# A change to a kernel

A Trainium2 kernel in Tile for eight cores. Each change is traced through the code before it is run; then its result is given, and at the end why.

## The inputs

From the reference program:

~~~python
kernel_name = 'mk_cond_resid_d1_seqx_r4_46257e'
~~~

The reference program's inputs, by name, type and shape, before any split over the cores:

~~~text
x: bfloat16 [8, 256, 256]
cond_256: bfloat16 [8, 64]
L0_cond_Wq: bfloat16 [256, 256]
L0_cond_Wk: bfloat16 [256, 256]
L0_cond_Wv: bfloat16 [256, 256]
L0_cond_Wo: bfloat16 [256, 256]
L0_cond_g1w: bfloat16 [256, 64]
L0_cond_g1b: bfloat16 [256]
L0_cond_b1w: bfloat16 [256, 64]
L0_cond_b1b: bfloat16 [256]
L0_cond_g2w: bfloat16 [256, 64]
L0_cond_g2b: bfloat16 [256]
L0_cond_b2w: bfloat16 [256, 64]
L0_cond_b2b: bfloat16 [256]
L0_cond_gate_w: bfloat16 [1024, 256]
L0_cond_hid_w: bfloat16 [1024, 256]
L0_cond_out_w: bfloat16 [256, 1024]
~~~

## The kernel

This version passes the check below.

~~~python
from concourse import mybir, masks
from concourse.libnrt import (
    PhysicalAddress,
    get_dma_mask_from_physical,
    logical_to_physical_core_id,
)
BF = mybir.dt.bfloat16
F32 = mybir.dt.float32
ACT = mybir.ActivationFunctionType
ALU = mybir.AluOpType
AX = mybir.AxisListType
ALL = ("core_a", "core_b", "hbm")
W = "L0_cond_"
def input_shard_spec():
    return {"x": (ALL, None, None), "cond_256": (ALL, None)}
def kernel(tc, ins, outs):
    nc = tc.nc
    out = outs[0]
    groups = [list(range(8))]
    from contextlib import ExitStack
    with ExitStack() as st:
        pool = st.enter_context(tc.sbuf_pool(name="sb", bufs=1))
        ppool = st.enter_context(tc.sbuf_pool(name="pp", bufs=3))
        psS = st.enter_context(tc.psum_pool(name="psS", bufs=2))
        psO = st.enter_context(tc.psum_pool(name="psO", bufs=1))
        psW = st.enter_context(tc.psum_pool(name="psW", bufs=2))
        def T(shape, dt, name):
            return pool.tile(shape, dt, name=name)
        ident = T([128, 128], BF, "ident")
        masks.make_identity(nc, ident[:])
        x = T([128, 2, 256], BF, "x")
        nc.sync.dma_start(out=x[:], in_=ins["x"][0].rearrange("(c p) d -> p c d", p=128))
        wn = {}
        for k in ("Wq", "Wk", "Wv", "Wo"):
            wn[k] = T([128, 2, 256], BF, "n" + k)
            nc.sync.dma_start(out=wn[k][:], in_=ins[W + k].rearrange("(c p) d -> p c d", p=128))
        for k in ("gate_w", "hid_w"):
            wn[k] = T([128, 8, 256], BF, "n" + k)
            nc.sync.dma_start(out=wn[k][:], in_=ins[W + k].rearrange("(c p) d -> p c d", p=128))
        wn["out_w"] = T([128, 2, 1024], BF, "nout_w")
        nc.sync.dma_start(
            out=wn["out_w"][:], in_=ins[W + "out_w"].rearrange("(c p) d -> p c d", p=128)
        )
        tb = T([128, 64], BF, "tb")
        nc.scalar.dma_start(out=tb[:], in_=ins["cond_256"].broadcast_to([128, 64]))
        cw = T([128, 4, 2, 64], BF, "cw")
        cb = T([8, 128], BF, "cb")
        for i, k in enumerate(("g1", "b1", "g2", "b2")):
            eng = nc.scalar if i < 2 else nc.gpsimd
            eng.dma_start(out=cw[:, i], in_=ins[W + k + "w"].rearrange("(c p) t -> p c t", p=128))
            nc.gpsimd.dma_start(
                out=cb[2 * i : 2 * i + 2, :], in_=ins[W + k + "b"].rearrange("(c p) -> c p", p=128)
            )
        cprod = T([128, 8, 64], F32, "cprod")
        nc.vector.tensor_tensor(
            cprod[:],
            cw[:].rearrange("p a c t -> p (a c) t"),
            tb[:].unsqueeze(1).broadcast_to([128, 8, 64]),
            ALU.mult,
        )
        csum = T([128, 8], F32, "csum")
        nc.vector.tensor_reduce(csum[:], cprod[:], AX.X, ALU.add)
        cbp = psW.tile([128, 8], BF, name="wk", tag="wk")
        nc.tensor.transpose(cbp[:], cb[:], ident[:8, :8])
        cond = T([128, 4, 2], F32, "cond")
        nc.vector.tensor_tensor(cond[:].rearrange("p a c -> p (a c)"), csum[:], cbp[:], ALU.add)
        eps = T([128, 1], F32, "eps")
        nc.vector.memset(eps[:], 1e-6)
        def norm_T(src, srcs_bf, gi, tagn):
            ss = T([128, 2], F32, "ss" + tagn)
            sq = T([128, 2, 256], F32, "sq" + tagn)
            for c in range(2):
                nc.scalar.activation(sq[:, c], src[:, c], ACT.Square, accum_out=ss[:, c : c + 1])
            ln = T([128, 2], F32, "ln" + tagn)
            nc.scalar.activation(ln[:], ss[:], ACT.Ln, scale=1.0 / 256, bias=eps[:])
            rstd = T([128, 2], F32, "rstd" + tagn)
            nc.scalar.activation(rstd[:], ln[:], ACT.Exp, scale=-0.5)
            xh = T([128, 2, 256], BF, "xh" + tagn)
            xT = T([128, 2, 256], BF, "xT" + tagn)
            for c in range(2):
                nc.vector.tensor_scalar(xh[:, c], src[:, c], rstd[:, c : c + 1], None, ALU.mult)
            for d in range(2):
                ps = psW.tile([128, 256], BF, name="wk", tag="wk")
                for c in range(2):
                    nc.tensor.transpose(
                        ps[:, c * 128 : (c + 1) * 128], xh[:, c, d * 128 : (d + 1) * 128], ident[:]
                    )
                nc.vector.tensor_scalar(
                    xT[:, d], ps[:], cond[:, gi, d : d + 1], cond[:, gi + 1, d : d + 1], ALU.mult, ALU.add
                )
            return xT
        wT = {}
        def trans_w(k, padded=False):
            w = wn[k]
            for cc in range(2):
                ps = psW.tile([128, 256], BF, name="wk", tag="wk")
                for oc in range(2):
                    nc.tensor.transpose(
                        ps[:, oc * 128 : (oc + 1) * 128], w[:, oc, cc * 128 : (cc + 1) * 128], ident[:]
                    )
                if padded:
                    nc.vector.tensor_copy(
                        wT[k][:, cc, :, 0:16], ps[:].rearrange("p (h d) -> p h d", d=16)
                    )
                else:
                    nc.vector.tensor_copy(wT[k][:, cc], ps[:])
        for k in ("Wq", "Wk"):
            wT[k] = T([128, 2, 16, 32], BF, "t" + k)
            nc.gpsimd.memset(wT[k][:], 0.0)
        for k in ("Wv", "Wo"):
            wT[k] = T([128, 2, 256], BF, "t" + k)
        vaug = T([128, 2, 16, 17], BF, "vaug")
        nc.gpsimd.memset(vaug[:, :, :, 16:17], 1.0)
        xT = norm_T(x, None, 0, "1")
        trans_w("Wq", True)
        trans_w("Wk", True)
        trans_w("Wv")
        qk = {}
        for k in ("Wq", "Wk"):
            qk[k] = T([128, 4, 256], BF, "qk" + k)
            ps = psS.tile([128, 4, 256], F32, name="S", tag="S")
            for g in range(4):
                for cc in range(2):
                    nc.tensor.matmul(
                        ps[:, g],
                        wT[k][:, cc].rearrange("p h d -> p (h d)")[:, g * 128 : (g + 1) * 128],
                        xT[:, cc],
                        start=cc == 0,
                        stop=cc == 1,
                    )
            if k == "Wq":
                nc.vector.tensor_copy(qk[k][:], ps[:])
            else:
                nc.scalar.copy(qk[k][:], ps[:])
        ps = psW.tile([128, 2, 256], F32, name="wk", tag="wk")
        for mc in range(2):
            for cc in range(2):
                nc.tensor.matmul(
                    ps[:, mc], xT[:, cc, mc * 128 : (mc + 1) * 128], wT["Wv"][:, cc], start=cc == 0, stop=cc == 1
                )
        nc.vector.tensor_copy(
            vaug[:, :, :, 0:16], ps[:].rearrange("p m (h d) -> p m h d", d=16)
        )
        O = [psO.tile([128, 16, 17], F32, name=f"O{lc}") for lc in range(2)]
        qT, kT = qk["Wq"], qk["Wk"]
        for pr in range(8):
            S = psS.tile([128, 2, 2, 256], F32, name="S", tag="S")
            for mc in range(2):
                for i in range(2):
                    h = 2 * pr + i
                    g, j = h // 4, h % 4
                    nc.tensor.matmul(
                        S[:, i, mc],
                        kT[32 * j : 32 * j + 16, g, mc * 128 : (mc + 1) * 128],
                        qT[32 * j : 32 * j + 16, g],
                        start=True,
                        stop=True,
                    )
            P = ppool.tile([128, 2, 2, 256], BF, name="P")
            nc.scalar.activation(P[:], S[:], ACT.Exp, scale=0.25)
            for i in range(2):
                h = 2 * pr + i
                for lc in range(2):
                    for mc in range(2):
                        nc.tensor.matmul(
                            O[lc][:, h],
                            P[:, i, mc, lc * 128 : (lc + 1) * 128],
                            vaug[:, mc, h],
                            start=mc == 0,
                            stop=mc == 1,
                        )
        trans_w("Wo")
        gT = T([128, 2, 1024], BF, "gT")
        hT = T([128, 2, 1024], BF, "hT")
        for k, dst in (("gate_w", gT), ("hid_w", hT)):
            for d in range(2):
                ps = psW.tile([128, 1024], BF, name="wk", tag="wk")
                for hc in range(8):
                    nc.tensor.transpose(
                        ps[:, hc * 128 : (hc + 1) * 128], wn[k][:, hc, d * 128 : (d + 1) * 128], ident[:]
                    )
                nc.vector.tensor_copy(dst[:, d], ps[:])
        oT = T([128, 8, 256], BF, "owT")
        for hh in range(2):
            ps = psW.tile([128, 4, 256], BF, name="wk", tag="wk")
            for q in range(4):
                for oc in range(2):
                    hc = hh * 4 + q
                    nc.tensor.transpose(
                        ps[:, q, oc * 128 : (oc + 1) * 128],
                        wn["out_w"][:, oc, hc * 128 : (hc + 1) * 128],
                        ident[:],
                    )
            nc.vector.tensor_copy(oT[:, hh * 4 : hh * 4 + 4], ps[:])
        on = T([128, 2, 16, 16], BF, "on")
        rz = T([128, 2, 16], F32, "rz")
        for lc in range(2):
            nc.vector.reciprocal(rz[:, lc], O[lc][:, :, 16])
            nc.vector.tensor_tensor(
                on[:, lc], O[lc][:, :, 0:16], rz[:, lc].unsqueeze(2).broadcast_to([128, 16, 16]), ALU.mult
            )
        onT = T([128, 2, 256], BF, "onT")
        for d in range(2):
            ps = psW.tile([128, 256], BF, name="wk", tag="wk")
            for lc in range(2):
                nc.tensor.transpose(
                    ps[:, lc * 128 : (lc + 1) * 128],
                    on[:, lc].rearrange("p h d -> p (h d)")[:, d * 128 : (d + 1) * 128],
                    ident[:],
                )
            nc.vector.tensor_copy(onT[:, d], ps[:])
        x1 = T([128, 2, 256], F32, "x1")
        xx = T([128, 2, 256], F32, "xx")
        ps = psW.tile([128, 2, 256], F32, name="wk", tag="wk")
        for lc in range(2):
            for d in range(2):
                nc.tensor.matmul(
                    ps[:, lc], onT[:, d, lc * 128 : (lc + 1) * 128], wT["Wo"][:, d], start=d == 0, stop=d == 1
                )
        nc.vector.tensor_tensor(x1[:], ps[:], x[:], ALU.add)
        nc.gpsimd.tensor_tensor(xx[:], x1[:], x[:], ALU.add)
        x2T = norm_T(x1, None, 2, "2")
        act = T([128, 8, 256], BF, "act")
        Y = [psO.tile([128, 256], F32, name=f"Y{lc}", tag=f"O{lc}") for lc in range(2)]
        for q in range(4):
            gh = psS.tile([128, 2, 2, 256], F32, name="S", tag="S")
            for i, wt in enumerate((gT, hT)):
                for j in range(2):
                    hc = q * 2 + j
                    for d in range(2):
                        nc.tensor.matmul(
                            gh[:, i, j], wt[:, d, hc * 128 : (hc + 1) * 128], x2T[:, d], start=d == 0, stop=d == 1
                        )
            sg = ppool.tile([128, 2, 256], BF, name="sg")
            nc.scalar.activation(sg[:], gh[:, 0], ACT.Silu)
            nc.vector.tensor_tensor(act[:, 2 * q : 2 * q + 2], gh[:, 1], sg[:], ALU.mult)
        for lc in range(2):
            for hc in range(8):
                nc.tensor.matmul(
                    Y[lc][:], act[:, hc, lc * 128 : (lc + 1) * 128], oT[:, hc], start=hc == 0, stop=hc == 7
                )
        y = T([128, 2, 256], BF, "y")
        for lc in range(2):
            nc.vector.tensor_tensor(y[:, lc], Y[lc][:], xx[:, lc], ALU.add)
        recv = T([128, 8, 2, 256], BF, "recv")
        with tc.collective(replica_groups=groups, shared_outs=[recv[:]], sems=1) as cc:
            (arr,) = cc.sems
            for arm in tc.SwitchCoreId([mybir.EngineType.Pool, mybir.EngineType.SP, mybir.EngineType.Activation]):
                rank = arm.logical % 8
                base = arm.logical - rank
                dst = logical_to_physical_core_id(base, arm.node_id_4, trn_type="TRN2")
                total = 0
                if rank == 0:
                    cc.wait_entry_barrier(synchronizes=[recv[:]])
                for r in range(1, 8):
                    src = logical_to_physical_core_id(base + r, arm.node_id_4, trn_type="TRN2")
                    mask = get_dma_mask_from_physical(src, dst)
                    total += bin(mask).count("1")
                    if r == rank:
                        pa = PhysicalAddress.from_phys(dst, node_id=arm.node_id_4)
                        cc.remote_dma(
                            recv[:, r],
                            y[:],
                            remote_sem=arr,
                            pid=pa.pnc,
                            routing_id=pa.rid,
                            dma_engine_mask=mask,
                        )
                if rank == 0:
                    nc.scalar.dma_start(out=out[0].rearrange("(c p) d -> p c d", p=128), in_=y[:])
                    cc.wait_inc(arr, total, acquire=[recv[:]])
                    nc.sync.dma_start(
                        out=out[1:8].rearrange("b (c p) d -> p b c d", p=128), in_=recv[:, 1:8]
                    )
~~~

## The check

Each version is built for the chip and then run in the instruction-level simulator with its race detector on. The run must end, and the outputs must be finite and agree with the reference within bounds. A version can fail by a data race, a semaphore race, a deadlock, NaN or inf, wrong values, a read of memory that it has not written, or a refusal by the build. The simulator fills memory that was never written with NaN and refuses most reads of bytes that still belong to an earlier tile. Tile gives a tile its slot at its first write; tiles of one tag take their slots in the order in which the code first writes them, while other ready work may be reordered; a deadlock over slots is found when the kernel is built. The race detector takes semaphore waits and drains, with what follows from them, as order. Queue order serves between TensorE's matmuls and transposes, except in the row-tile case below; on another engine it does not order a compute instruction's write after an earlier compute instruction's read, whatever the distance. It also counts as data races, when nothing orders them, two engines on one PSUM bank and 32-partition quadrant, reads included; two matmuls from different row tiles of one tiling mode into one bank and quadrant; and two Pool instructions in which different Q7 cores both read or both write the same 16 partitions, the cores being counted from each operand's start partition. A wait on an engine's compute instruction covers its earlier compute instructions. Most reads of SBUF or PSUM bytes last written under another tensor's name are refused, padding included.

## Change 1, to the kernel above

~~~diff
--- before.py
+++ after.py
@@ -1,3 +1,4 @@
+from contextlib import ExitStack
 from concourse import mybir, masks
 from concourse.libnrt import (
     PhysicalAddress,
@@ -9,266 +10,360 @@
 ACT = mybir.ActivationFunctionType
 ALU = mybir.AluOpType
 AX = mybir.AxisListType
+ET = mybir.EngineType
 ALL = ("core_a", "core_b", "hbm")
 W = "L0_cond_"
 def input_shard_spec():
     return {"x": (ALL, None, None), "cond_256": (ALL, None)}
 def kernel(tc, ins, outs):
+    with ExitStack() as st:
+        st.enter_context(
+            tc.manual_schedule(engines={ET.PE, ET.Activation, ET.DVE, ET.Pool, ET.SP})
+        )
+        body(tc, ins, outs, st)
+def body(tc, ins, outs, st):
     nc = tc.nc
     out = outs[0]
-    groups = [list(range(8))]
-    from contextlib import ExitStack
-    with ExitStack() as st:
-        pool = st.enter_context(tc.sbuf_pool(name="sb", bufs=1))
-        ppool = st.enter_context(tc.sbuf_pool(name="pp", bufs=3))
-        psS = st.enter_context(tc.psum_pool(name="psS", bufs=2))
-        psO = st.enter_context(tc.psum_pool(name="psO", bufs=1))
-        psW = st.enter_context(tc.psum_pool(name="psW", bufs=2))
-        def T(shape, dt, name):
-            return pool.tile(shape, dt, name=name)
-        ident = T([128, 128], BF, "ident")
-        masks.make_identity(nc, ident[:])
-        x = T([128, 2, 256], BF, "x")
-        nc.sync.dma_start(out=x[:], in_=ins["x"][0].rearrange("(c p) d -> p c d", p=128))
-        wn = {}
-        for k in ("Wq", "Wk", "Wv", "Wo"):
-            wn[k] = T([128, 2, 256], BF, "n" + k)
-            nc.sync.dma_start(out=wn[k][:], in_=ins[W + k].rearrange("(c p) d -> p c d", p=128))
-        for k in ("gate_w", "hid_w"):
-            wn[k] = T([128, 8, 256], BF, "n" + k)
-            nc.sync.dma_start(out=wn[k][:], in_=ins[W + k].rearrange("(c p) d -> p c d", p=128))
-        wn["out_w"] = T([128, 2, 1024], BF, "nout_w")
-        nc.sync.dma_start(
-            out=wn["out_w"][:], in_=ins[W + "out_w"].rearrange("(c p) d -> p c d", p=128)
-        )
-        tb = T([128, 64], BF, "tb")
-        nc.scalar.dma_start(out=tb[:], in_=ins["cond_256"].broadcast_to([128, 64]))
-        cw = T([128, 4, 2, 64], BF, "cw")
-        cb = T([8, 128], BF, "cb")
-        for i, k in enumerate(("g1", "b1", "g2", "b2")):
-            eng = nc.scalar if i < 2 else nc.gpsimd
-            eng.dma_start(out=cw[:, i], in_=ins[W + k + "w"].rearrange("(c p) t -> p c t", p=128))
-            nc.gpsimd.dma_start(
-                out=cb[2 * i : 2 * i + 2, :], in_=ins[W + k + "b"].rearrange("(c p) -> c p", p=128)
-            )
-        cprod = T([128, 8, 64], F32, "cprod")
+    pool = st.enter_context(tc.sbuf_pool(name="sb", bufs=1))
+    ppool = st.enter_context(tc.sbuf_pool(name="pp", bufs=3))
+    psS = st.enter_context(tc.psum_pool(name="psS", bufs=2))
+    psO = st.enter_context(tc.psum_pool(name="psO", bufs=1))
+    psW = st.enter_context(tc.psum_pool(name="psW", bufs=2))
+    def T(shape, dt, name):
+        return pool.tile(shape, dt, name=name)
+    x = T([128, 2, 256], BF, "x")
+    nc.sync.dma_start(out=x[:], in_=ins["x"][0].rearrange("(c p) d -> p c d", p=128))
+    cw = T([128, 4, 2, 64], BF, "cw")
+    tb = T([128, 64], BF, "tb")
+    cb = T([8, 128], BF, "cb")
+    def load_cw(eng, i, k):
+        eng.dma_start(out=cw[:, i], in_=ins[W + k + "w"].rearrange("(c p) t -> p c t", p=128))
+    def load_cb(eng, i, k):
+        eng.dma_start(out=cb[2 * i : 2 * i + 2, :], in_=ins[W + k + "b"].rearrange("(c p) -> c p", p=128))
+    wn = {}
+    def load_w(eng, k):
+        r, c = ins[W + k].shape
+        wn[k] = T([128, r // 128, c], BF, "n" + k)
+        eng.dma_start(out=wn[k][:], in_=ins[W + k].rearrange("(c p) d -> p c d", p=128))
+    load_cw(nc.sync, 0, "g1")
+    nc.sync.dma_start(out=tb[:], in_=ins["cond_256"].broadcast_to([128, 64]))
+    load_w(nc.sync, "Wq")
+    load_cw(nc.sync, 1, "b1")
+    load_w(nc.sync, "Wk")
+    load_w(nc.sync, "Wv")
+    load_w(nc.sync, "gate_w")
+    load_w(nc.sync, "Wo")
+    load_w(nc.sync, "hid_w")
+    load_cw(nc.sync, 2, "g2")
+    load_cw(nc.sync, 3, "b2")
+    load_w(nc.sync, "out_w")
+    nc.scalar.preload_act_table_set("exp_and_others")
+    wz = T([128, 512], BF, "wz")
+    nc.vector.memset(wz[:], 0.0)
+    ident = T([128, 128], BF, "ident")
+    nc.vector.memset(ident[:], 0.0)
+    masks.make_identity(nc, ident[:], nomemset=True)
+    load_cb(nc.gpsimd, 0, "g1")
+    load_cb(nc.gpsimd, 1, "b1")
+    vaug = T([128, 2, 16, 17], BF, "vaug")
+    nc.vector.memset(vaug[:, :, :, 16:17], 1.0)
+    par = T([128, 2], F32, "par")
+    nc.vector.tensor_reduce(
+        par[:], ident[:].rearrange("p (j e i) -> p e j i", e=2, i=16), AX.XY, ALU.add
+    )
+    wps = psS.tile([128, 1024], F32, name="S", tag="S")
+    for i in range(7):
+        nc.tensor.matmul(wps[:, 0:512], wz[:, 0:128], wz[:], start=True, stop=True)
+    sq = T([128, 2, 256], BF, "sq")
+    def mean_sq(dst, src, eng):
+        if eng is nc.scalar:
+            nc.scalar.activation(sq[:, 0], src, ACT.Square, scale=1.0 / 16, accum_out=dst)
+        else:
+            nc.vector.scalar_tensor_tensor(sq[:, 1], src, 1.0 / 256, src, ALU.mult, ALU.mult, accum_out=dst)
+    nhalf = T([128, 2], F32, "nhalf")
+    nc.vector.memset(nhalf[:], -0.5)
+    def inv_root(dst, m):
+        nc.vector.tensor_scalar(m, m, 1e-6, None, ALU.add)
+        nc.gpsimd.tensor_tensor(dst, m, nhalf[:, 0 : dst.shape[1]], ALU.pow)
+    cprod = T([128, 4, 2, 64], F32, "cprod")
+    csum = T([128, 4, 2], F32, "csum")
+    cond = T([128, 4, 2], F32, "cond")
+    def cond_mul(i, n):
         nc.vector.tensor_tensor(
-            cprod[:],
-            cw[:].rearrange("p a c t -> p (a c) t"),
-            tb[:].unsqueeze(1).broadcast_to([128, 8, 64]),
+            cprod[:, i : i + n].rearrange("p a c t -> p (a c) t"),
+            cw[:, i : i + n].rearrange("p a c t -> p (a c) t"),
+            tb[:].unsqueeze(1).broadcast_to([128, 2 * n, 64]),
             ALU.mult,
         )
-        csum = T([128, 8], F32, "csum")
-        nc.vector.tensor_reduce(csum[:], cprod[:], AX.X, ALU.add)
-        cbp = psW.tile([128, 8], BF, name="wk", tag="wk")
-        nc.tensor.transpose(cbp[:], cb[:], ident[:8, :8])
-        cond = T([128, 4, 2], F32, "cond")
-        nc.vector.tensor_tensor(cond[:].rearrange("p a c -> p (a c)"), csum[:], cbp[:], ALU.add)
-        eps = T([128, 1], F32, "eps")
-        nc.vector.memset(eps[:], 1e-6)
-        def norm_T(src, srcs_bf, gi, tagn):
-            ss = T([128, 2], F32, "ss" + tagn)
-            sq = T([128, 2, 256], F32, "sq" + tagn)
-            for c in range(2):
-                nc.scalar.activation(sq[:, c], src[:, c], ACT.Square, accum_out=ss[:, c : c + 1])
-            ln = T([128, 2], F32, "ln" + tagn)
-            nc.scalar.activation(ln[:], ss[:], ACT.Ln, scale=1.0 / 256, bias=eps[:])
-            rstd = T([128, 2], F32, "rstd" + tagn)
-            nc.scalar.activation(rstd[:], ln[:], ACT.Exp, scale=-0.5)
-            xh = T([128, 2, 256], BF, "xh" + tagn)
-            xT = T([128, 2, 256], BF, "xT" + tagn)
-            for c in range(2):
-                nc.vector.tensor_scalar(xh[:, c], src[:, c], rstd[:, c : c + 1], None, ALU.mult)
+        nc.vector.tensor_reduce(csum[:, i : i + n], cprod[:, i : i + n], AX.X, ALU.add)
+    def cond_fin(i, n, cbp):
+        nc.vector.tensor_tensor(
+            cond[:, i : i + n].rearrange("p a c -> p (a c)"),
+            csum[:, i : i + n].rearrange("p a c -> p (a c)"),
+            cbp[:, 0 : 2 * n],
+            ALU.add,
+        )
+    ms = T([128, 2], F32, "ms")
+    rstd = T([128, 2], F32, "rstd")
+    mean_sq(ms[:, 0:1], x[:, 0], nc.scalar)
+    mean_sq(ms[:, 1:2], x[:, 1], nc.vector)
+    inv_root(rstd[:], ms[:])
+    load_cb(nc.gpsimd, 2, "g2")
+    load_cb(nc.gpsimd, 3, "b2")
+    cond_mul(0, 1)
+    xh = T([128, 2, 256], BF, "xh")
+    for c in range(2):
+        nc.vector.tensor_scalar(xh[:, c], x[:, c], rstd[:, c : c + 1], None, ALU.mult)
+    wT = {}
+    for k in ("Wq", "Wk", "Wv", "Wo"):
+        wT[k] = T([128, 2, 256], BF, "t" + k)
+    def trans_w(k, evac):
+        ps = psW.tile([128, 2, 256], BF, name="wk", tag="wk")
+        for c in range(2):
+            for o in range(2):
+                nc.tensor.transpose(
+                    ps[:, c, o * 128 : (o + 1) * 128], wn[k][:, o, c * 128 : (c + 1) * 128], ident[:]
+                )
+        evac(wT[k][:], ps[:])
+    trans_w("Wq", nc.scalar.copy)
+    cbp = psO.tile([128, 8], BF, name="cbp", tag="O0")
+    nc.tensor.transpose(cbp[:, 0:4], cb[0:4, :], ident[:4, :4])
+    xps = psW.tile([128, 2, 256], BF, name="wk", tag="wk")
+    for c in range(2):
+        for d in range(2):
+            nc.tensor.transpose(
+                xps[:, d, c * 128 : (c + 1) * 128], xh[:, c, d * 128 : (d + 1) * 128], ident[:]
+            )
+    cond_mul(1, 1)
+    cond_fin(0, 2, cbp)
+    xT = T([128, 2, 256], BF, "xT")
+    nc.vector.tensor_scalar(xT[:, 0], xps[:, 0], cond[:, 0, 0:1], cond[:, 1, 0:1], ALU.mult, ALU.add)
+    nc.scalar.activation(xT[:, 1], xps[:, 1], ACT.Identity, bias=cond[:, 1, 1:2], scale=cond[:, 0, 1:2])
+    trans_w("Wk", nc.vector.tensor_copy)
+    qT = T([128, 2, 256], BF, "qT")
+    kT = T([128, 2, 2, 256], BF, "kT")
+    pq = psS.tile([128, 2, 2, 256], F32, name="S", tag="S")
+    for c in range(2):
+        for i, k in enumerate(("Wq", "Wk")):
+            for cc in range(2):
+                nc.tensor.matmul(
+                    pq[:, c, i], wT[k][:, cc, c * 128 : (c + 1) * 128], xT[:, cc], start=cc == 0, stop=cc == 1
+                )
+    nc.vector.tensor_copy(qT[:, 0], pq[:, 0, 0])
+    nc.scalar.mul(kT[:, 0, 0], pq[:, 0, 1], par[:, 0:1])
+    nc.scalar.mul(kT[:, 1, 0], pq[:, 0, 1], par[:, 1:2])
+    nc.vector.tensor_copy(qT[:, 1], pq[:, 1, 0])
+    nc.vector.tensor_scalar(kT[:, 0, 1], pq[:, 1, 1], par[:, 0:1], None, ALU.mult)
+    nc.vector.tensor_scalar(kT[:, 1, 1], pq[:, 1, 1], par[:, 1:2], None, ALU.mult)
+    O = [psO.tile([128, 16, 17], F32, name=f"O{lc}", tag=f"O{lc}") for lc in range(2)]
+    S, P = {}, {}
+    def scores(s):
+        lc, c, e = s // 4, s // 2 % 2, s % 2
+        S[s] = psS.tile([128, 4, 2, 128], F32, name="S", tag="S")
+        for mc in range(2):
+            for j in range(4):
+                nc.tensor.matmul(
+                    S[s][:, j, mc],
+                    kT[32 * j : 32 * j + 32, e, c, mc * 128 : (mc + 1) * 128],
+                    qT[32 * j : 32 * j + 32, c, lc * 128 : (lc + 1) * 128],
+                    start=True,
+                    stop=True,
+                )
+    def expo(s):
+        P[s] = ppool.tile([128, 4, 2, 128], BF, name="P")
+        nc.scalar.activation(P[s][:], S[s][:], ACT.Exp, scale=0.25)
+    def pv(s):
+        lc, c, e = s // 4, s // 2 % 2, s % 2
+        for j in range(4):
+            h = 8 * c + 2 * j + e
+            for mc in range(2):
+                nc.tensor.matmul(O[lc][:, h], P[s][:, j, mc], vaug[:, mc, h], start=mc == 0, stop=mc == 1)
+    gT = T([128, 2, 1024], BF, "gT")
+    hT = T([128, 2, 1024], BF, "hT")
+    oT = T([128, 8, 256], BF, "owT")
+    def trans_gh(k, d):
+        ps = psW.tile([128, 1024], BF, name="wk", tag="wk")
+        for hc in range(8):
+            nc.tensor.transpose(
+                ps[:, hc * 128 : (hc + 1) * 128], wn[k][:, hc, d * 128 : (d + 1) * 128], ident[:]
+            )
+        nc.vector.tensor_copy((gT if k == "gate_w" else hT)[:, d], ps[:])
+    def trans_o(hh):
+        ps = psW.tile([128, 4, 256], BF, name="wk", tag="wk")
+        for q in range(4):
+            for oc in range(2):
+                hc = hh * 4 + q
+                nc.tensor.transpose(
+                    ps[:, q, oc * 128 : (oc + 1) * 128], wn["out_w"][:, oc, hc * 128 : (hc + 1) * 128], ident[:]
+                )
+        nc.vector.tensor_copy(oT[:, hh * 4 : hh * 4 + 4], ps[:])
+    on = T([128, 2, 16, 16], BF, "on")
+    rz = T([128, 2, 16], F32, "rz")
+    onT = T([128, 2, 2, 128], BF, "onT")
+    ms2 = T([128, 2], F32, "ms2")
+    rstd2 = T([128, 2], F32, "rstd2")
+    xh2 = T([128, 2, 256], BF, "xh2")
+    x2T = T([128, 2, 2, 128], BF, "x2T")
+    X1 = {}
+    def chain_on(lc):
+        nc.vector.reciprocal(rz[:, lc], O[lc][:, :, 16])
+        nc.vector.tensor_tensor(
+            on[:, lc], O[lc][:, :, 0:16], rz[:, lc].unsqueeze(2).broadcast_to([128, 16, 16]), ALU.mult
+        )
+    def chain_ont(lc):
+        ps = psW.tile([128, 2, 128], BF, name="wk", tag="wk")
+        for d in range(2):
+            nc.tensor.transpose(
+                ps[:, d], on[:, lc].rearrange("p h d -> p (h d)")[:, d * 128 : (d + 1) * 128], ident[:]
+            )
+        nc.vector.tensor_copy(onT[:, lc], ps[:])
+    def chain_x1(lc):
+        X1[lc] = psO.tile([128, 256], F32, name="X1", tag=f"O{lc}")
+        nc.tensor.matmul(X1[lc][:], ident[:], x[:, lc], start=True, stop=False)
+        for d in range(2):
+            nc.tensor.matmul(X1[lc][:], onT[:, lc, d], wT["Wo"][:, d], start=False, stop=d == 1)
+    def chain_ms(lc):
+        mean_sq(ms2[:, lc : lc + 1], X1[lc][:], nc.scalar)
+        inv_root(rstd2[:, lc : lc + 1], ms2[:, lc : lc + 1])
+    def chain_xh(lc):
+        nc.vector.tensor_scalar(xh2[:, lc], X1[lc][:], rstd2[:, lc : lc + 1], None, ALU.mult)
+    def chain_xt(lc):
+        ps = psW.tile([128, 2, 128], BF, name="wk", tag="wk")
+        for d in range(2):
+            nc.tensor.transpose(ps[:, d], xh2[:, lc, d * 128 : (d + 1) * 128], ident[:])
+        nc.vector.tensor_scalar(
+            x2T[:, lc, 0], ps[:, 0], cond[:, 2, 0:1], cond[:, 3, 0:1], ALU.mult, ALU.add
+        )
+        if lc:
+            nc.scalar.activation(
+                x2T[:, lc, 1], ps[:, 1], ACT.Identity, bias=cond[:, 3, 1:2], scale=cond[:, 2, 1:2]
+            )
+        else:
+            nc.vector.tensor_scalar(
+                x2T[:, lc, 1], ps[:, 1], cond[:, 2, 1:2], cond[:, 3, 1:2], ALU.mult, ALU.add
+            )
+    act = T([128, 2, 8, 128], BF, "act")
+    y = [T([128, 256], BF, f"y{lc}") for lc in range(2)]
+    GH = {}
+    def ffn_mm(lc, q, i):
+        if i == 0:
+            GH[lc, q] = psS.tile([128, 2, 4, 128], F32, name="S", tag="S")
+        for j in range(4):
+            hc = q * 4 + j
             for d in range(2):
-                ps = psW.tile([128, 256], BF, name="wk", tag="wk")
-                for c in range(2):
-                    nc.tensor.transpose(
-                        ps[:, c * 128 : (c + 1) * 128], xh[:, c, d * 128 : (d + 1) * 128], ident[:]
-                    )
-                nc.vector.tensor_scalar(
-                    xT[:, d], ps[:], cond[:, gi, d : d + 1], cond[:, gi + 1, d : d + 1], ALU.mult, ALU.add
-                )
-            return xT
-        wT = {}
-        def trans_w(k, padded=False):
-            w = wn[k]
-            for cc in range(2):
-                ps = psW.tile([128, 256], BF, name="wk", tag="wk")
-                for oc in range(2):
-                    nc.tensor.transpose(
-                        ps[:, oc * 128 : (oc + 1) * 128], w[:, oc, cc * 128 : (cc + 1) * 128], ident[:]
-                    )
-                if padded:
-                    nc.vector.tensor_copy(
-                        wT[k][:, cc, :, 0:16], ps[:].rearrange("p (h d) -> p h d", d=16)
+                nc.tensor.matmul(
+                    GH[lc, q][:, i, j],
+                    (gT, hT)[i][:, d, hc * 128 : (hc + 1) * 128],
+                    x2T[:, lc, d],
+                    start=d == 0,
+                    stop=d == 1,
+                )
+    def ffn_act(lc, q):
+        sg = ppool.tile([128, 4, 128], BF, name="sg")
+        nc.scalar.activation(sg[:], GH[lc, q][:, 0], ACT.Silu)
+        nc.vector.tensor_tensor(act[:, lc, 4 * q : 4 * q + 4], GH[lc, q][:, 1], sg[:], ALU.mult)
+    def ffn_x(lc):
+        nc.tensor.matmul(X1[lc][:], ident[:], x[:, lc], start=False, stop=False)
+    def ffn_out(lc, q):
+        for hc in range(4 * q, 4 * q + 4):
+            nc.tensor.matmul(X1[lc][:], act[:, lc, hc], oT[:, hc], start=False, stop=hc == 7)
+        if q == 1:
+            (nc.vector.tensor_copy if lc else nc.scalar.copy)(y[lc][:], X1[lc][:])
+    scores(0)
+    scores(1)
+    trans_w("Wv", nc.vector.tensor_copy)
+    vps = psW.tile([128, 2, 256], F32, name="wk", tag="wk")
+    for mc in range(2):
+        for cc in range(2):
+            nc.tensor.matmul(
+                vps[:, mc], xT[:, cc, mc * 128 : (mc + 1) * 128], wT["Wv"][:, cc], start=cc == 0, stop=cc == 1
+            )
+    nc.vector.tensor_copy(vaug[:, :, :, 0:16], vps[:].rearrange("p m (h d) -> p m h d", d=16))
+    def step(s):
+        expo(s)
+        if s + 2 < 8:
+            scores(s + 2)
+        pv(s)
+    step(0)
+    trans_gh("gate_w", 0)
+    step(1)
+    trans_gh("gate_w", 1)
+    step(2)
+    trans_w("Wo", nc.vector.tensor_copy)
+    trans_gh("hid_w", 0)
+    step(3)
+    chain_on(0)
+    trans_gh("hid_w", 1)
+    step(4)
+    chain_ont(0)
+    chain_x1(0)
+    nc.tensor.transpose(cbp2 := psW.tile([128, 8], BF, name="wk", tag="wk")[:], cb[:], ident[:8, :8])
+    cond_mul(2, 2)
+    cond_fin(2, 2, cbp2[:, 4:8])
+    trans_o(0)
+    step(5)
+    chain_ms(0)
+    chain_xh(0)
+    trans_o(1)
+    step(6)
+    chain_xt(0)
+    step(7)
+    nc.scalar.preload_act_table_set("silu_and_others")
+    chain_on(1)
+    ffn_mm(0, 0, 0)
+    ffn_mm(0, 0, 1)
+    chain_ont(1)
+    chain_x1(1)
+    chain_ms(1)
+    ffn_act(0, 0)
+    ffn_mm(0, 1, 0)
+    ffn_mm(0, 1, 1)
+    ffn_x(0)
+    chain_xh(1)
+    ffn_out(0, 0)
+    chain_xt(1)
+    ffn_act(0, 1)
+    ffn_mm(1, 0, 0)
+    ffn_mm(1, 0, 1)
+    ffn_act(1, 0)
+    ffn_out(0, 1)
+    ffn_mm(1, 1, 0)
+    ffn_mm(1, 1, 1)
+    ffn_x(1)
+    ffn_act(1, 1)
+    ffn_out(1, 0)
+    ffn_out(1, 1)
+    recv = {
+        (lc, f): T([128, 4 if f else 3, 256], BF, f"recv{lc}{f}") for lc in range(2) for f in range(2)
+    }
+    outv = out.rearrange("b (c p) d -> p c b d", p=128)
+    with tc.collective(
+        replica_groups=[list(range(8))], shared_outs=[r[:] for r in recv.values()], sems=4
+    ) as cc:
+        for arm in tc.SwitchCoreId([ET.Pool, ET.SP, ET.Activation]):
+            rank = arm.logical % 8
+            base = arm.logical - rank
+            phys = [
+                logical_to_physical_core_id(base + r, arm.node_id_4, trn_type="TRN2") for r in range(8)
+            ]
+            pa = PhysicalAddress.from_phys(phys[0], node_id=arm.node_id_4)
+            masks_ = [get_dma_mask_from_physical(phys[r], phys[0]) if r else 0 for r in range(8)]
+            if rank == 0:
+                cc.wait_entry_barrier(synchronizes=[r[:] for r in recv.values()])
+            for lc in range(2):
+                if rank:
+                    f = rank // 4
+                    cc.remote_dma(
+                        recv[lc, f][:, rank - (4 if f else 1)],
+                        y[lc][:],
+                        remote_sem=cc.sems[2 * lc + f],
+                        pid=pa.pnc,
+                        routing_id=pa.rid,
+                        dma_engine_mask=masks_[rank],
                     )
                 else:
-                    nc.vector.tensor_copy(wT[k][:, cc], ps[:])
-        for k in ("Wq", "Wk"):
-            wT[k] = T([128, 2, 16, 32], BF, "t" + k)
-            nc.gpsimd.memset(wT[k][:], 0.0)
-        for k in ("Wv", "Wo"):
-            wT[k] = T([128, 2, 256], BF, "t" + k)
-        vaug = T([128, 2, 16, 17], BF, "vaug")
-        nc.gpsimd.memset(vaug[:, :, :, 16:17], 1.0)
-        xT = norm_T(x, None, 0, "1")
-        trans_w("Wq", True)
-        trans_w("Wk", True)
-        trans_w("Wv")
-        qk = {}
-        for k in ("Wq", "Wk"):
-            qk[k] = T([128, 4, 256], BF, "qk" + k)
-            ps = psS.tile([128, 4, 256], F32, name="S", tag="S")
-            for g in range(4):
-                for cc in range(2):
-                    nc.tensor.matmul(
-                        ps[:, g],
-                        wT[k][:, cc].rearrange("p h d -> p (h d)")[:, g * 128 : (g + 1) * 128],
-                        xT[:, cc],
-                        start=cc == 0,
-                        stop=cc == 1,
-                    )
-            if k == "Wq":
-                nc.vector.tensor_copy(qk[k][:], ps[:])
-            else:
-                nc.scalar.copy(qk[k][:], ps[:])
-        ps = psW.tile([128, 2, 256], F32, name="wk", tag="wk")
-        for mc in range(2):
-            for cc in range(2):
-                nc.tensor.matmul(
-                    ps[:, mc], xT[:, cc, mc * 128 : (mc + 1) * 128], wT["Wv"][:, cc], start=cc == 0, stop=cc == 1
-                )
-        nc.vector.tensor_copy(
-            vaug[:, :, :, 0:16], ps[:].rearrange("p m (h d) -> p m h d", d=16)
-        )
-        O = [psO.tile([128, 16, 17], F32, name=f"O{lc}") for lc in range(2)]
-        qT, kT = qk["Wq"], qk["Wk"]
-        for pr in range(8):
-            S = psS.tile([128, 2, 2, 256], F32, name="S", tag="S")
-            for mc in range(2):
-                for i in range(2):
-                    h = 2 * pr + i
-                    g, j = h // 4, h % 4
-                    nc.tensor.matmul(
-                        S[:, i, mc],
-                        kT[32 * j : 32 * j + 16, g, mc * 128 : (mc + 1) * 128],
-                        qT[32 * j : 32 * j + 16, g],
-                        start=True,
-                        stop=True,
-                    )
-            P = ppool.tile([128, 2, 2, 256], BF, name="P")
-            nc.scalar.activation(P[:], S[:], ACT.Exp, scale=0.25)
-            for i in range(2):
-                h = 2 * pr + i
-                for lc in range(2):
-                    for mc in range(2):
-                        nc.tensor.matmul(
-                            O[lc][:, h],
-                            P[:, i, mc, lc * 128 : (lc + 1) * 128],
-                            vaug[:, mc, h],
-                            start=mc == 0,
-                            stop=mc == 1,
-                        )
-        trans_w("Wo")
-        gT = T([128, 2, 1024], BF, "gT")
-        hT = T([128, 2, 1024], BF, "hT")
-        for k, dst in (("gate_w", gT), ("hid_w", hT)):
-            for d in range(2):
-                ps = psW.tile([128, 1024], BF, name="wk", tag="wk")
-                for hc in range(8):
-                    nc.tensor.transpose(
-                        ps[:, hc * 128 : (hc + 1) * 128], wn[k][:, hc, d * 128 : (d + 1) * 128], ident[:]
-                    )
-                nc.vector.tensor_copy(dst[:, d], ps[:])
-        oT = T([128, 8, 256], BF, "owT")
-        for hh in range(2):
-            ps = psW.tile([128, 4, 256], BF, name="wk", tag="wk")
-            for q in range(4):
-                for oc in range(2):
-                    hc = hh * 4 + q
-                    nc.tensor.transpose(
-                        ps[:, q, oc * 128 : (oc + 1) * 128],
-                        wn["out_w"][:, oc, hc * 128 : (hc + 1) * 128],
-                        ident[:],
-                    )
-            nc.vector.tensor_copy(oT[:, hh * 4 : hh * 4 + 4], ps[:])
-        on = T([128, 2, 16, 16], BF, "on")
-        rz = T([128, 2, 16], F32, "rz")
-        for lc in range(2):
-            nc.vector.reciprocal(rz[:, lc], O[lc][:, :, 16])
-            nc.vector.tensor_tensor(
-                on[:, lc], O[lc][:, :, 0:16], rz[:, lc].unsqueeze(2).broadcast_to([128, 16, 16]), ALU.mult
-            )
-        onT = T([128, 2, 256], BF, "onT")
-        for d in range(2):
-            ps = psW.tile([128, 256], BF, name="wk", tag="wk")
-            for lc in range(2):
-                nc.tensor.transpose(
-                    ps[:, lc * 128 : (lc + 1) * 128],
-                    on[:, lc].rearrange("p h d -> p (h d)")[:, d * 128 : (d + 1) * 128],
-                    ident[:],
-                )
-            nc.vector.tensor_copy(onT[:, d], ps[:])
-        x1 = T([128, 2, 256], F32, "x1")
-        xx = T([128, 2, 256], F32, "xx")
-        ps = psW.tile([128, 2, 256], F32, name="wk", tag="wk")
-        for lc in range(2):
-            for d in range(2):
-                nc.tensor.matmul(
-                    ps[:, lc], onT[:, d, lc * 128 : (lc + 1) * 128], wT["Wo"][:, d], start=d == 0, stop=d == 1
-                )
-        nc.vector.tensor_tensor(x1[:], ps[:], x[:], ALU.add)
-        nc.gpsimd.tensor_tensor(xx[:], x1[:], x[:], ALU.add)
-        x2T = norm_T(x1, None, 2, "2")
-        act = T([128, 8, 256], BF, "act")
-        Y = [psO.tile([128, 256], F32, name=f"Y{lc}", tag=f"O{lc}") for lc in range(2)]
-        for q in range(4):
-            gh = psS.tile([128, 2, 2, 256], F32, name="S", tag="S")
-            for i, wt in enumerate((gT, hT)):
-                for j in range(2):
-                    hc = q * 2 + j
-                    for d in range(2):
-                        nc.tensor.matmul(
-                            gh[:, i, j], wt[:, d, hc * 128 : (hc + 1) * 128], x2T[:, d], start=d == 0, stop=d == 1
-                        )
-            sg = ppool.tile([128, 2, 256], BF, name="sg")
-            nc.scalar.activation(sg[:], gh[:, 0], ACT.Silu)
-            nc.vector.tensor_tensor(act[:, 2 * q : 2 * q + 2], gh[:, 1], sg[:], ALU.mult)
-        for lc in range(2):
-            for hc in range(8):
-                nc.tensor.matmul(
-                    Y[lc][:], act[:, hc, lc * 128 : (lc + 1) * 128], oT[:, hc], start=hc == 0, stop=hc == 7
-                )
-        y = T([128, 2, 256], BF, "y")
-        for lc in range(2):
-            nc.vector.tensor_tensor(y[:, lc], Y[lc][:], xx[:, lc], ALU.add)
-        recv = T([128, 8, 2, 256], BF, "recv")
-        with tc.collective(replica_groups=groups, shared_outs=[recv[:]], sems=1) as cc:
-            (arr,) = cc.sems
-            for arm in tc.SwitchCoreId([mybir.EngineType.Pool, mybir.EngineType.SP, mybir.EngineType.Activation]):
-                rank = arm.logical % 8
-                base = arm.logical - rank
-                dst = logical_to_physical_core_id(base, arm.node_id_4, trn_type="TRN2")
-                total = 0
-                if rank == 0:
-                    cc.wait_entry_barrier(synchronizes=[recv[:]])
-                for r in range(1, 8):
-                    src = logical_to_physical_core_id(base + r, arm.node_id_4, trn_type="TRN2")
-                    mask = get_dma_mask_from_physical(src, dst)
-                    total += bin(mask).count("1")
-                    if r == rank:
-                        pa = PhysicalAddress.from_phys(dst, node_id=arm.node_id_4)
-                        cc.remote_dma(
-                            recv[:, r],
-                            y[:],
-                            remote_sem=arr,
-                            pid=pa.pnc,
-                            routing_id=pa.rid,
-                            dma_engine_mask=mask,
-                        )
-                if rank == 0:
-                    nc.scalar.dma_start(out=out[0].rearrange("(c p) d -> p c d", p=128), in_=y[:])
-                    cc.wait_inc(arr, total, acquire=[recv[:]])
-                    nc.sync.dma_start(
-                        out=out[1:8].rearrange("b (c p) d -> p b c d", p=128), in_=recv[:, 1:8]
-                    )
+                    nc.scalar.dma_start(out=outv[:, lc, 0], in_=y[lc][:])
+                    for f, rs in ((0, range(1, 4)), (1, range(4, 8))):
+                        n = sum(bin(masks_[r]).count("1") for r in rs)
+                        cc.wait_inc(cc.sems[2 * lc + f], n, acquire=[recv[lc, f][:]])
+                        nc.sync.dma_start(out=outv[:, lc, rs.start : rs.stop], in_=recv[lc, f][:])
~~~

### Trace

1. The diff, in order.
 - Top: `manual_schedule` over five engines, with the body moved out of `kernel`.
 - Loads: most weights go on `nc.sync` and `cb` on `nc.gpsimd`; tiles `x`, `cw`, `tb`, `cb`, `wn`.
 - Warm-up: `wz`, `ident` (memset, then `nomemset=True`), `par`, and `wps` in tag "S".
 - Norm: `mean_sq`, and `inv_root` with a Pool `pow`; tiles `sq`, `ms`, `nhalf`.
 - Conditioning: done in parts; `cbp` in tag "O0", `cbp2` in tag "wk".
 - Projections: unpadded `wT`, one `pq` in tag "S", `kT` [128,2,2,256] masked by `par`.
 - Attention: `scores` now writes `S[s]` [128,4,2,128] with four row positions; `expo` and `pv` follow.
 - Second half: per-`lc` chains; `X1` in tags O0/O1 accumulates the residual and the output; `GH` in tag "S".
 - End: four `recv` tiles, four semaphores, two sends per core.

2. PSUM space.
 - Tag "S": `wps`, `pq`, `S[s]` and `GH` are each 1024 fp32 = 4096 bytes, two banks. Two slots take four banks.
 - psO: O0 and O1 need 16*17*4 = 1088 bytes, one bank each, so two banks.
 - psW: the largest tile is 2048 bytes (`vps`, 512 fp32; `trans_gh`, 1024 bf16). Two slots take two banks.
 - The total is 8 of 8, so it fits.

3. Is the `par` mask right, and who writes it? `ident` is memset and filled before the reduce.
 - Partition p = 32j + 16e + i, so the view `"p (j e i) -> p e j i"` summed over `XY` gives 1 where p has parity e, else 0.
 - `kT[:, e, c]` is `pq[:, c, 1]` times `par[:, e]`. All four (e, c) pairs are written: two by `nc.scalar.mul`, two by `tensor_scalar`.
 - Head h = 8c + 2j + e sits at rows 32j + 16e of chunk c. A 32-row contraction with the other 16 rows of `kT` zeroed yields one head's scores. The values are right.

4. Do the accumulation groups of `pq` break each other? `pq[:, c, i]` is 1 KiB, so two groups share a bank. Each group runs cc=0 and cc=1 back to back before the next `start`. A later `start` clears bits, not data, so finished sums stay. `vps`, `GH` and `pv` follow the same order. These are full-height contractions (K=128), so no two row tiles arise there. Closed.

5. `scores`, by bytes. `S[s]` has shape [128, 4, 2, 128] in fp32. `S[s][:, j, mc]` starts at (256j + 128mc)*4 = 1024j + 512mc bytes.
 - mc=0: j=0 at 0, j=1 at 1024, j=2 at 2048, j=3 at 3072.
 - mc=1: 512, 1536, 2560, 3584.
 - A bank is 2048 bytes. So j=0 and j=1 share the tile's first bank, and j=2 and j=3 its second.

6. Which row tiles do these use? The operands are `kT[32 * j : 32 * j + 32, ...]` and `qT[32 * j : 32 * j + 32, ...]`. The contraction starts at partition 0, 32, 64 or 96 with K=32, which gives four different row tiles of one tiling mode. The output is 128 columns wide (M=128), so every matmul writes all four quadrants.
 - First trip, s=0, mc=0: j=0 writes bank 0 from row tile 0, and the next instruction, j=1, writes bank 0 from row tile 32.
 - Next, j=2 and j=3 write bank 1 from row tiles 64 and 96.
 - With mc=1, j=0 returns to bank 0 after j=1 used it.
 - Trips s=1 through s=7 repeat this in alternating slots.

7. Does anything order j=0 against j=1? Both are TensorE instructions, with none between them on another engine and no wait. On PSUM, the Trainium skill says different row tiles may not access one bank at the same time and that software must synchronise them; it measured `PSUM_COLLISION` for such pairs, or silently wrong sums for very narrow ones. Queue order serves TensorE except in exactly this case. Bank tracking serialises pairs of two engines; two TensorE instructions get only queue order. Here one tile holds all four. `manual_schedule` fixes an order and adds no stated wait.

8. Did the earlier kernel have the same overlap? There `S` was [128, 2, 2, 256], so `S[:, i, mc]` put i=0 in one bank and i=1 in the next. The heads of one `pr` have different j but different i, hence different banks. Each bank had one row tile per slot use, and its reuse waited on the `Exp` read. The new layout gives that separation up: the suspicion stands.

9. Slots and deadlock. Tag "S" order is `wps`, `pq`, S0, S1, then S(s+2) after `expo(s)`; GH(0,0) needs S6 freed and GH(0,1) needs S7 freed, both read earlier in the code. GH(1,0) follows `ffn_act(0, 0)` and GH(1,1) follows `ffn_act(0, 1)`. O0 passes from `cbp` (last read in `cond_fin(0, 2, cbp)`) to `O[0]`, then to `X1[0]` after `chain_on(0)`. No cycle.

10. `X1` after its `stop`. `start=True` on the ident matmul, then Wo, then `mean_sq` and `xh2` read it; `ffn_x` and `ffn_out` add with `start=False`. No other tile starts in that bank in between, so the bits stay set and the sum is x1 + x + FFN. Reads against the later writes are two-engine pairs, which Tile orders. Values agree.

11. ScalarE and VectorE sharing a bank: `pq[:, 0, 0]` by VectorE and `pq[:, 0, 1]` by ScalarE, likewise `xps`. These are two-engine pairs in one tile, which bank tracking serialises. In `ffn_act` the halves of `GH` are 2048 bytes each, so separate banks.

12. New operands. Pool's `pow` reads `ms` and `nhalf` in SBUF, both written first, and touches no PSUM. The legality of `ALU.pow` there and the body of `preload_act_table_set` are not printed; the Trainium skill does not say. `sq` in bf16 is discarded, while its sums go to fp32 `ms`.

13. Collective. For each `lc`, f=0 gathers ranks 1–3 into indices 0–2 and f=1 ranks 4–7 into 0–3. Each of the four semaphores counts the mask bits of its own senders and is waited on once. `recv` is acquired before the store. Closed.

14. Weighing. The only fault found is in `scores`: row tiles j=0/1 and j=2/3 write the same bank and the same quadrants with only queue order between them. It arises at s=0 on every schedule, before any output exists. The unprinted builder checks in step 12 are only a small alternative. The forecast is a data race in PSUM.

Verdict before the run: it fails with a data race (chance of passing: 4 in 100).

### Result

The version failed with a data race.

~~~text
concourse.bass_interp.WorkerRaceCondition: Worker process crashed during simulation: 1 (exit code 1), 2 (exit code 1), 3 (exit code 1), 4 (exit code 1), 5 (exit code 1), 6 (exit code 1), 7 (exit code 1), 8 (exit code 1)
Worker 1 raised bass_rust.PsumBankConflict: PSUM bank conflict (core 0): PE WRITE(S_237) and the earlier PE WRITE(S_237) both use PSUM bank 0, partitions 0-31, and nothing orders them: the earlier instruction is PE instruction #58 and engine PE is only synchronized with PE instructions through #56. PSUM collision: two Tensor Engine matmuls from different row tiles (stationary operands at SBUF partitions 0 and 32, tiling mode 32x128) write the same PSUM bank quadrant (partitions 0-127 and 0-127) without ordering. The PE array runs different row tiles of one tiling mode concurrently; on trn2 thi [cut]
Prior Instruction I-238 :  PE Matmult out=[dt.float32@S_237_set:[[1024, 128], [1, 128]]] in=[dt.bfloat16@qT_205_set:[[512, 32], [1, 128]], dt.bfloat16@kT_206_set:[[1024, 32], [1, 128]]] start_tensor_calc=True stop_tensor_calc=True tile_size=(32, 128) tile_position=(0, 0) ldweights=False  layer=timed_kernel
Current Instruction I-239 :  PE Matmult out=[dt.float32@S_237_set+256:[[1024, 128], [1, 128]]] in=[dt.bfloat16@qT_205_set+16384:[[512, 32], [1, 128]], dt.bfloat16@kT_206_set+32768:[[1024, 32], [1, 128]]] start_tensor_calc=True stop_tensor_calc=True tile_size=(32, 128) tile_position=(32, 0) ldweights=False  layer=timed_kernel
Prior Instruction Traceback:
File "kernel.py", line 23, in kernel
body(tc, ins, outs, st)
File "kernel.py", line 272, in body
scores(0)
File "kernel.py", line 165, in scores
nc.tensor.matmul(
~~~

## Trying a fix

Step 7 already found this fault. I-238 and I-239 are j=0 and j=1 of `scores(0)`, `mc` 0: tile positions (0, 0) and (32, 0), output offsets 0 and 256 fp32, both in PSUM bank 0 of `S_237`, ordered only through PE instruction #56.

~~~diff
--- before.py
+++ after.py
@@ -159,10 +159,11 @@
     S, P = {}, {}
     def scores(s):
-        lc, c, e = s // 4, s // 2 % 2, s % 2
+        lc, c, g = s // 4, s // 2 % 2, s % 2
         S[s] = psS.tile([128, 4, 2, 128], F32, name="S", tag="S")
         for mc in range(2):
-            for j in range(4):
+            for i in range(4):
+                j, e = 2 * g + i // 2, i % 2
                 nc.tensor.matmul(
-                    S[s][:, j, mc],
+                    S[s][:, i, mc],
                     kT[32 * j : 32 * j + 32, e, c, mc * 128 : (mc + 1) * 128],
                     qT[32 * j : 32 * j + 32, c, lc * 128 : (lc + 1) * 128],
@@ -174,9 +175,10 @@
         nc.scalar.activation(P[s][:], S[s][:], ACT.Exp, scale=0.25)
     def pv(s):
-        lc, c, e = s // 4, s // 2 % 2, s % 2
-        for j in range(4):
+        lc, c, g = s // 4, s // 2 % 2, s % 2
+        for i in range(4):
+            j, e = 2 * g + i // 2, i % 2
             h = 8 * c + 2 * j + e
             for mc in range(2):
-                nc.tensor.matmul(O[lc][:, h], P[s][:, j, mc], vaug[:, mc, h], start=mc == 0, stop=mc == 1)
+                nc.tensor.matmul(O[lc][:, h], P[s][:, i, mc], vaug[:, mc, h], start=mc == 0, stop=mc == 1)
     gT = T([128, 2, 1024], BF, "gT")
     hT = T([128, 2, 1024], BF, "hT")
~~~

Indices 0 and 1 fill the first bank from row tile 2g, indices 2 and 3 the second from 2g + 1, so each bank has one row tile until `Exp` reads it. Steps 0 to 3 still cover all 16 heads of lc=0, and `pv` uses the same mapping. Sizes stay at 8 banks. The remaining risk is a fault hidden behind the first crash, such as `pow` on Pool or the later `X1` accumulation; that is the smaller weight. Chance of passing: 86 in 100.

The patched version stopped with an error in the simulator.

~~~text
concourse.bass_interp.WorkerFailure: Worker process crashed during simulation: 1 (exit code 1), 2 (exit code 1), 3 (exit code 1), 4 (exit code 1), 5 (exit code 1), 6 (exit code 1), 7 (exit code 1), 8 (exit code 1)
Worker 1 raised RuntimeError: I-542: start=False matmul into X1_414 outside an open accumulation group in that PSUM bank (none started, already stopped, or the data belongs to another group): missing start=True?
(The other workers' errors are in this exception's `raised`, and on stderr.)
~~~

### A second try, on top of the first

The first try closed its fault: the conflict on `S_237` is gone, and a fault it hid now shows. I-542 is a `start=False` matmul into `X1_414` with no open group. By a count of the code it is likely `ffn_x(0)`. `chain_x1` opens the group with `start=True` on `ident`, and its Wo matmul at d=1 carries `stop=True`. `mean_sq` and `chain_xh` then read the finished x1. `ffn_x`, and after it `ffn_out`, add with `start=False` to a group already stopped; step 10 reasoned only from the bits. `ffn_x(1)` slips likewise. The repair tried here supplies an open group holding 2x plus the Wo product. Leaving the first group open would make both reads fall inside it, so `ffn_x` instead opens a new one and rebuilds that sum there, for both `lc`.

~~~diff
--- before.py
+++ after.py
@@ -266,5 +266,8 @@
         nc.vector.tensor_tensor(act[:, lc, 4 * q : 4 * q + 4], GH[lc, q][:, 1], sg[:], ALU.mult)
     def ffn_x(lc):
+        nc.tensor.matmul(X1[lc][:], ident[:], x[:, lc], start=True, stop=False)
         nc.tensor.matmul(X1[lc][:], ident[:], x[:, lc], start=False, stop=False)
+        for d in range(2):
+            nc.tensor.matmul(X1[lc][:], onT[:, lc, d], wT["Wo"][:, d], start=False, stop=False)
     def ffn_out(lc, q):
         for hc in range(4 * q, 4 * q + 4):
~~~

The new group starts over all 256 columns of `X1[lc]`, adds x twice and the Wo product, and stays open until `ffn_out` stops it at hc=7. The overwrite comes after the reads by `mean_sq` and `chain_xh`, two-engine pairs that Tile orders; `onT` and `wT["Wo"]` keep their own tiles. No PSUM space is added, only three matmuls per `lc`. What remains is a further hidden fault in the collective or a value bound. Chance of passing: 89 in 100.

The patched version passed the check.

The second run confirms the whole patched version under the check; it was not run on a chip. The first try cures the race and adds no order: the banks are kept apart. The second cures the group fault by opening a real group in `ffn_x`. It gives up carrying the x1 sum on in `X1`, for three more matmuls per `lc`. `stop=False` in place of `stop=d == 1` in `chain_x1` would hold the first group open, but the reads by `mean_sq` and `chain_xh` would then fall inside it; no run tested that.

## Why change 1 failed

The rule that decides the race is in the message and on the Trainium skill's PSUM page: different row tiles of one tiling mode may not write one bank and quadrant unordered, and queue order does not order them. Before the change, `S[:, i, mc]` over [128, 2, 2, 256] gave each bank a single row tile until `Exp` had read it.

The second fault has a rule of the simulator: for the matmuls of this kernel, one with `start=False` must fall in an accumulation group still open in its bank, and `stop=True` closes the group. Before the change, the residual and the output were added outside PSUM, and `Y[lc]` ran from `start=hc == 0` to `stop=hc == 7` with no read between.

A chip would be harmed by the first fault: the skill page reports this collision measured on trn2, as error 1004 at four or more fp32 columns per matmul. For the second, the same page says that the stop mark has no observable effect on hardware and that the bits stay set, so there the resumed sum would still add, and the second patch serves only the simulator's rule. This kernel on a chip was not run.

The trace in hindsight. Steps 5 to 7 decided the race: the byte offsets, the row tiles and the missing order. Recounted, the bank offsets and the eight-bank total hold. Step 8 also holds: the passing kernel kept i=0 and i=1 in different banks.

Step 12 left `ALU.pow` and `preload_act_table_set` open as unprinted; the patched version passed with both in place. Step 10 reasoned rightly that the bits stay set in `X1`, but it left out that `stop` closes the group for the simulator. The first try's run refused the reuse that the step had found sound, so step 14's "The only fault found is in `scores`" was one fault short. Step 1's "two sends per core" is wrong for rank 0, which sends nothing; ranks 1 to 7 send twice each. Neither failure turned on it. Step 9's slot order was borne out, since the patched version keeps it.

To carry over. When a change re-lays a PSUM tile written by matmuls whose operands start at different 32-partition rows, compute each output's bank and quadrants, and check that no two row tiles of one tiling mode write the same bank and quadrant unless more than TensorE queue order, such as a wait, stands between them. When it resumes a sum in PSUM, check also that no `stop=True` has closed the group before the next `start=False`.
